# Final GNN layer: when the output row indices are staged on the Activation queue, and how far the Pool scatters trail the gathers

A Trainium2 kernel in raw Bass, reviewed for correctness before it was run.

## The reference

~~~python
import numpy as np
import jax
import jax.numpy as jnp
def _softmax(x, axis=-1):
    return jax.nn.softmax(x, axis=axis)
def _gelu(x):
    return jax.nn.gelu(x, approximate=True)
def _silu(x):
    return jax.nn.silu(x)
def _sigmoid(x):
    return jax.nn.sigmoid(x)
def _layernorm(x, axis=-1, eps=1e-05):
    m = jnp.mean(x, axis=axis, keepdims=True)
    v = jnp.var(x, axis=axis, keepdims=True)
    return (x - m) / jnp.sqrt(v + eps)
def _scatter_add(tgt, idx, src, axis=0):
    return tgt.at[idx].add(src)
def _segment_sum(src, seg, n):
    return jax.ops.segment_sum(src, seg, n)
kernel_name = 'mk_gnn_resnorm_d4_gnn_r64_a272b0'
def setup_inputs(seed: int=0):
    np.random.seed(seed)
    _w = jnp.asarray
    def _rec_inputs():
        import jax
        import jax.numpy as jnp
        _gk = jax.random.key(seed)
        x = -0.0001006 + 1 * jax.random.normal(jax.random.fold_in(_gk, 1), (100000, 48), jnp.float32)
        src = jax.random.randint(jax.random.fold_in(_gk, 2), (50000,), 0, 100000, jnp.int32)
        dst = jax.random.randint(jax.random.fold_in(_gk, 3), (50000,), 0, 100000, jnp.int32)
        _o = jnp.argsort(dst, stable=True)
        src = src[_o]
        dst = dst[_o]
        edge_attr_48 = -4.21973e-05 + 0.999841 * jax.random.normal(jax.random.fold_in(_gk, 12), (50000, 48), jnp.float32)
        edge_type_8 = jax.random.randint(jax.random.fold_in(_gk, 13), (50000,), 0, 8, jnp.int32)
        edge_weight = jax.random.uniform(jax.random.fold_in(_gk, 14), (50000,), jnp.float32, 0.0, 1)
        edge_weight1 = jax.random.uniform(jax.random.fold_in(_gk, 15), (50000, 1), jnp.float32, 0.0, 1)
        return (x, src, dst, edge_attr_48, edge_type_8, edge_weight, edge_weight1)
    x, src, dst, edge_attr_48, edge_type_8, edge_weight, edge_weight1 = _rec_inputs()
    def _L0_gnn_setup():
        import jax, jax.numpy as jnp
        import numpy as np
        N_NODES = 100000
        N_EDGES = 25000
        D_FEAT = 48
        key = jax.random.key(seed)
        k1, k2, k3, k4 = jax.random.split(key, 4)
        node_feat = jax.random.normal(k1, (N_NODES, D_FEAT), dtype=jnp.float32)
        edge_feat = jax.random.normal(k2, (N_EDGES, D_FEAT), dtype=jnp.float32)
        src = jax.random.randint(k3, (N_EDGES,), 0, N_NODES, dtype=jnp.int32)
        dst = jax.random.randint(k4, (N_EDGES,), 0, N_NODES, dtype=jnp.int32)
        eps = jnp.zeros((1,), dtype=jnp.float32)
        return {'node_feat': node_feat, 'edge_feat': edge_feat, 'src': src, 'dst': dst, 'eps': eps}
    _L0_gnn_all = _L0_gnn_setup()
    _L0_gnn_in = {k: v for k, v in _L0_gnn_all.items() if k in ('eps',)}
    del _L0_gnn_all
    def _L1_gnn_setup():
        import jax, jax.numpy as jnp
        import numpy as np
        K = 10
        ALPHA = 0.1
        N_NODES = 100000
        N_EDGES = 25000
        D_FEAT = 48
        key = jax.random.key(seed)
        k1, k2, k3, k4 = jax.random.split(key, 4)
        feat = jax.random.normal(k1, (N_NODES, D_FEAT), dtype=jnp.float32)
        edge_weight = jax.random.uniform(k2, (N_EDGES,), dtype=jnp.float32)
        src = jax.random.randint(k3, (N_EDGES,), 0, N_NODES, dtype=jnp.int32)
        dst = jax.random.randint(k4, (N_EDGES,), 0, N_NODES, dtype=jnp.int32)
        return {'feat': feat, 'edge_weight': edge_weight, 'src': src, 'dst': dst}
    _L1_gnn_all = _L1_gnn_setup()
    _L1_gnn_in = {k: v for k, v in _L1_gnn_all.items() if k in ()}
    del _L1_gnn_all
    def _L2_gnn_setup():
        import jax, jax.numpy as jnp
        import numpy as np
        N_NODES = 50000
        N_EDGES = 25000
        IN_FEAT = 48
        OUT_FEAT = 48
        NUM_RELS = 8
        key = jax.random.key(seed)
        ks = jax.random.split(key, 9)
        s1 = float(np.sqrt(2.0) * np.sqrt(6.0 / (IN_FEAT + IN_FEAT)))
        s2 = float(np.sqrt(2.0) * np.sqrt(6.0 / (IN_FEAT + OUT_FEAT)))
        return {'inputs': jax.random.normal(ks[0], (N_NODES, IN_FEAT), dtype=jnp.float32), 'norm': jax.random.uniform(ks[1], (N_EDGES, 1), dtype=jnp.float32), 'weight1': jax.random.uniform(ks[2], (NUM_RELS, IN_FEAT, IN_FEAT), jnp.float32, -s1, s1), 'weight2': jax.random.uniform(ks[3], (NUM_RELS, IN_FEAT, OUT_FEAT), jnp.float32, -s2, s2), 'bias1': jax.random.normal(ks[4], (IN_FEAT,), dtype=jnp.float32) * 0.1, 'bias2': jax.random.normal(ks[5], (OUT_FEAT,), dtype=jnp.float32) * 0.1, 'src': jax.random.randint(ks[6], (N_EDGES,), 0, N_NODES, dtype=jnp.int64) if jax.config.jax_enable_x64 else jax.random.randint(ks[6], (N_EDGES,), 0, N_NODES).astype(jnp.int32), 'dst': jax.random.randint(ks[7], (N_EDGES,), 0, N_NODES).astype(jnp.int32), 'rel_type': jax.random.randint(ks[8], (N_EDGES,), 0, NUM_RELS).astype(jnp.int32)}
    _L2_gnn_all = _L2_gnn_setup()
    _L2_gnn_in = {k: v for k, v in _L2_gnn_all.items() if k in ('weight1', 'weight2', 'bias1', 'bias2')}
    del _L2_gnn_all
    def _L3_gnn_setup():
        import jax, jax.numpy as jnp
        import numpy as np
        N_NODES = 100000
        N_EDGES = 25000
        IN_FEAT = 48
        OUT_FEAT = 48
        key = jax.random.key(seed)
        k_h, k_src, k_dst, k_tw, k_tb, k_pw, k_pb = jax.random.split(key, 7)
        lim = 1.0 / np.sqrt(IN_FEAT)
        return {'h': jax.random.normal(k_h, (N_NODES, IN_FEAT), dtype=jnp.float32), 'theta_w': jax.random.uniform(k_tw, (OUT_FEAT, IN_FEAT), jnp.float32, -lim, lim), 'theta_b': jax.random.uniform(k_tb, (OUT_FEAT,), jnp.float32, -lim, lim), 'phi_w': jax.random.uniform(k_pw, (OUT_FEAT, IN_FEAT), jnp.float32, -lim, lim), 'phi_b': jax.random.uniform(k_pb, (OUT_FEAT,), jnp.float32, -lim, lim), 'src': jax.random.randint(k_src, (N_EDGES,), 0, N_NODES, dtype=jnp.int64), 'dst': jax.random.randint(k_dst, (N_EDGES,), 0, N_NODES, dtype=jnp.int64)}
    _L3_gnn_all = _L3_gnn_setup()
    _L3_gnn_in = {k: v for k, v in _L3_gnn_all.items() if k in ('theta_w', 'theta_b', 'phi_w', 'phi_b')}
    del _L3_gnn_all
    return {'x': x, 'src': src, 'dst': dst, 'edge_attr_48': edge_attr_48, 'edge_type_8': edge_type_8, 'edge_weight': edge_weight, 'edge_weight1': edge_weight1, 'L0_gnn_eps': _L0_gnn_in['eps'], 'L2_gnn_weight1': _L2_gnn_in['weight1'], 'L2_gnn_weight2': _L2_gnn_in['weight2'], 'L2_gnn_bias1': _L2_gnn_in['bias1'], 'L2_gnn_bias2': _L2_gnn_in['bias2'], 'L3_gnn_theta_w': _L3_gnn_in['theta_w'], 'L3_gnn_theta_b': _L3_gnn_in['theta_b'], 'L3_gnn_phi_w': _L3_gnn_in['phi_w'], 'L3_gnn_phi_b': _L3_gnn_in['phi_b']}
def reference(x, src, dst, edge_attr_48, edge_type_8, edge_weight, edge_weight1, L0_gnn_eps, L2_gnn_weight1, L2_gnn_weight2, L2_gnn_bias1, L2_gnn_bias2, L3_gnn_theta_w, L3_gnn_theta_b, L3_gnn_phi_w, L3_gnn_phi_b):
    import jax
    import jax.numpy as jnp
    def _L0_gnn_ref(node_feat, edge_feat, src, dst, eps):
        import jax, jax.numpy as jnp
        import numpy as np
        N_NODES = 100000
        N_EDGES = 25000
        D_FEAT = 48
        m = jax.nn.relu(node_feat[src] + edge_feat)
        neigh = jax.ops.segment_sum(m, dst, num_segments=N_NODES)
        return (1.0 + eps[0]) * node_feat + neigh
    def _L1_gnn_ref(feat, edge_weight, src, dst):
        import jax, jax.numpy as jnp
        import numpy as np
        K = 10
        ALPHA = 0.1
        N_NODES = 100000
        N_EDGES = 25000
        D_FEAT = 48
        n = feat.shape[0]
        feat_0 = feat
        def step(f, _):
            msg = f[src] * edge_weight[:, None]
            agg = jax.ops.segment_sum(msg, dst, num_segments=n)
            f = (1.0 - ALPHA) * agg + ALPHA * feat_0
            return (f, None)
        out, _ = jax.lax.scan(step, feat, None, length=K)
        return out
    def _L2_gnn_ref(inputs, norm, weight1, weight2, bias1, bias2, src, dst, rel_type):
        import jax, jax.numpy as jnp
        import numpy as np
        N_NODES = 50000
        N_EDGES = 25000
        IN_FEAT = 48
        OUT_FEAT = 48
        NUM_RELS = 8
        h1 = jax.nn.relu(jnp.einsum('ni,rij->nrj', inputs, weight1) + bias1)
        h2 = jnp.einsum('nrj,rjo->nro', h1, weight2)
        msg = h2[src, rel_type] * norm
        agg = jax.ops.segment_sum(msg, dst, num_segments=inputs.shape[0])
        return jax.nn.relu(agg + bias2)
    def _L3_gnn_ref(h, theta_w, theta_b, phi_w, phi_b, src, dst):
        import jax, jax.numpy as jnp
        import numpy as np
        N_NODES = 100000
        N_EDGES = 25000
        IN_FEAT = 48
        OUT_FEAT = 48
        phi_all = h @ phi_w.T + phi_b
        diff = h[dst] - h[src]
        e = diff @ theta_w.T + theta_b + phi_all[src]
        out = jax.ops.segment_max(e, dst, num_segments=N_NODES)
        out = jnp.where(jnp.isneginf(out), 0.0, out)
        return out
    x = _layernorm(x + _L0_gnn_ref(x, edge_attr_48, src, dst, L0_gnn_eps), axis=-1)
    x = _layernorm(x + _L1_gnn_ref(x, edge_weight, src, dst), axis=-1)
    x = _layernorm(x + _L2_gnn_ref(x, edge_weight1, L2_gnn_weight1, L2_gnn_weight2, L2_gnn_bias1, L2_gnn_bias2, src, dst, edge_type_8), axis=-1)
    x = _layernorm(x + _L3_gnn_ref(x, L3_gnn_theta_w, L3_gnn_theta_b, L3_gnn_phi_w, L3_gnn_phi_b, src, dst), axis=-1)
    return x
_drawn_inputs = setup_inputs
def setup_inputs(seed=0):
    import zlib
    import numpy as np
    out = dict(_drawn_inputs(seed))
    spreads = {}
    factors = {'edge_weight': 3.487, 'L2_gnn_bias1': 2.819}
    for name, (base, spread) in spreads.items():
        noise = np.random.default_rng([zlib.crc32(name.encode()), seed]).standard_normal(out[name].shape)
        drawn = base * np.exp(spread * noise) if base else spread * noise
        out[name] = jnp.asarray(drawn.astype(out[name].dtype))
    for name, factor in factors.items():
        out[name] = (out[name] * factor).astype(out[name].dtype)
    return out
~~~

## The kernel before

This version passed the check below.

Parts that the change does not touch are left out, as marked.

~~~python
import concourse.bass as bass
from concourse import mybir
from contextlib import ExitStack
F32, I32 = mybir.dt.float32, mybir.dt.int32
ALU, ACT, AX = mybir.AluOpType, mybir.ActivationFunctionType, mybir.AxisListType
N, E, F, R = 100000, 50000, 48, 8
P, T = 128, 4
GE = P * T
U = 4
NG = -(-E // (GE * U)) * U
NT = NG // U
EP = NG * GE
NC = (NG + 2) * T
RC = R * F // P
XW = F + 1
ROWS, CHUNKS = 39, 20
PG = NG // CHUNKS
assert PG * CHUNKS == NG and CHUNKS % 2 == 0
REST = N - P * ROWS * CHUNKS
RP, RR = 32, REST // 32
ZW = 1920
assert EP * F // P % ZW == 0
LN_EPS, ALPHA, STEPS = 1e-5, 0.1, 10
FAR = float(1 << 23)
LOW = 3.0e38
def wait(eng, sem, value):
    if not isinstance(value, int) or value > 0:
        eng.wait_ge(sem, value)
class Chain:
# ... lines 30 to 41 left out
class Scope(ExitStack):
# ... lines 43 to 45 left out
    def sem(self, name):
        self.made.append(self.enter_context(self.nc.semaphore(name)))
# ... lines 48 to 58 left out
def gnn(nc, a, out):
    ctx = ExitStack()
    with ctx:
        def sb(name, shape, dt=F32):
            return ctx.enter_context(nc.sbuf_tensor(name, shape, dt))
        def pair(name, shape, dt=F32):
            return [sb(f"{name}{b}", shape, dt) for b in range(2)]
        def sem(name):
            return ctx.enter_context(nc.semaphore(name))
        def sems(name):
            return [sem(f"{name}{b}") for b in range(2)]
        def dram(name, shape, dt=F32):
            return nc.dram_tensor(name, shape, dt, kind="Internal").ap()
# ... lines 72 to 98 left out
        posi = sb("posi", [P, NC], I32)
        outi = sb("outi", [P, NC], I32)
        idx2 = sb("idx2", [P, NC], I32)
        idxk = sb("idxk", [P, NC], I32)
# ... lines 103 to 108 left out
        XD = sb("XD", [P, NG * T * F])
        def xd(g):
            return XD[:, bass.ds(g * (T * F), T * F)].rearrange("p (t f) -> p t f", f=F)
        def col(ap, g):
            return ap[:, bass.ds(g * T, T)]
        def rows(table, g, base=0):
# ... lines 115 to 119 left out
        with ExitStack() as scope:
            xin = [scope.enter_context(nc.sbuf_tensor(f"xin{b}", [P, ROWS, XW], F32)) for b in range(2)]
            dr = scope.enter_context(nc.sbuf_tensor("dr", [NG, GE], I32))
            dp = scope.enter_context(nc.sbuf_tensor("dp", [NG, GE], I32))
            keepr = scope.enter_context(nc.sbuf_tensor("keepr", [NG, GE], F32))
            penr = scope.enter_context(nc.sbuf_tensor("penr", [NG, GE], F32))
# ... lines 126 to 134 left out
            with nc.Block() as block:
# ... lines 136 to 177 left out
                def _(dve):
# ... lines 179 to 190 left out
                    dc.then(nc.vector.tensor_scalar(t1[:, :], t1[:, :], FAR, None, ALU.mult))
                    dc.then(nc.vector.tensor_tensor(outi[:, :], t1[:, :], dst[:, :], ALU.add))
                    dc.then(nc.vector.tensor_scalar(t2[:, :], dst[:, :], float(XW), float(F), ALU.mult, ALU.add))
                    dc.then(nc.vector.tensor_tensor(posi[:, :], t1[:, :], t2[:, :], ALU.add))
# ... lines 195 to 207 left out
        with ExitStack() as scope:
            def sc(name, shape, dt=F32):
                return scope.enter_context(nc.sbuf_tensor(name, shape, dt))
# ... lines 211 to 224 left out
            with nc.Block() as block:
# ... lines 226 to 252 left out
                def _(act):
                    def root(n, p, r, src_t, scale):
                        act.wait_ge(s_nvar, n + 1)
                        nc.scalar.activation(ns[0:p, 0:r], src_t[0:p, 0:r], ACT.Sqrt, bias=lneps[0:p, :], scale=scale).then_inc(s_nstd, 1)
# ... lines 257 to 259 left out
                    def work(n, p, r):
                        square(n * 2, p, r)
                        root(n * 4, p, r, nu, c2[0:p, :])
                        root(n * 4 + 1, p, r, nv, (1 + ALPHA) ** 2)
                        square(n * 2 + 1, p, r)
                        root(n * 4 + 2, p, r, nu, 1.0 / F)
                        root(n * 4 + 3, p, r, nv, 1.0 / F)
                    def stage(i, b):
                        w = PG * T
                        wait(act, s_pos[b], i * 16 * w)
                        nc.scalar.copy(pidx[b][:, :], posi[:, bass.ds((i * 2 + b) * w, w)]).then_inc(s_pstage, 1)
                        nc.scalar.copy(pval[b][:, :], ef[:, bass.ds((i * 2 + b) * w, w)]).then_inc(s_pstage, 1)
                    stage(0, 0)
                    stage(0, 1)
# ... lines 274 to 342 left out
        def slots(name, shape, dt=F32, n=U, scope=ctx):
            return [scope.enter_context(nc.sbuf_tensor(f"{name}{s}", shape, dt)) for s in range(n)]
# ... lines 345 to 350 left out
        psT = [ctx.enter_context(nc.psum_tensor(f"psT{b}", [F, GE], F32)) for b in range(2)]
        psR = [ctx.enter_context(nc.psum_tensor(f"psR{b}", [P, T, F], F32)) for b in range(2)]
        psH = [ctx.enter_context(nc.psum_tensor(f"psH{q}", [P, GE], F32)) for q in range(RC)]
        psM = ctx.enter_context(nc.psum_tensor("psM", [F, GE], F32))
        def slot(ap, t):
            return ap.rearrange("f (p t) -> f p t", t=T)[:, :, t]
        def keep_row(r, g):
            return rows_dram[r:r + 1, bass.ds(g * GE, GE)].to_broadcast([F, GE])
        def turns(eng, body, n=NT):
            for s in range(U):
                body(0, s)
            with eng.Fori(1, n) as i:
                for s in range(U):
                    body(i, s)
        def back(i, s, n):
            return (i, s - n) if s >= n else (i - 1, s - n + U)
        def flat(rows_sb):
# ... lines 368 to 389 left out
        with Scope(nc) as scope:
# ... lines 391 to 394 left out
            ld, lq = (scope.enter_context(nc.sbuf_tensor(n, [P, T, F], F32)) for n in ("ld", "lq"))
            lm, lu, lv, lr, lw, ls = (scope.enter_context(nc.sbuf_tensor(n, [P, T], F32)) for n in ("lm", "lu", "lv", "lr", "lw", "ls"))
# ... lines 397 to 402 left out
            with nc.Block() as block:
                @block.sync
                def _(sp):
# ... lines 406 to 420 left out
                    def body(i, s):
                        load(i, s)
                        if not (isinstance(i, int) and s < 1):
                            store(*back(i, s, 1))
                        if not (isinstance(i, int) and s < 3):
                            store_x1(*back(i, s, 3))
                    turns(sp, body)
                    store(NT - 1, U - 1)
                    for s in range(1, U):
                        store_x1(NT - 1, s)
                    for b in range(2):
                        for done in (s_s1, s_s2, s_s3, s_x1):
                            sp.wait_ge(done[b], 16 * NG // 2)
                @block.scalar
                def _(act):
                    def stage(i, s):
                        g = i * U + s
                        wait(act, s_g[s], i * 32 * T)
                        nc.scalar.copy(ib[s][:, 0:T], col(src, g)).then_inc(s_stage, 1)
                        nc.scalar.copy(ib[s][:, T:2 * T], col(dstc, g)).then_inc(s_stage, 1)
                    def root(s_in, n, s_done, to, of, scale):
                        act.wait_ge(s_in, n + 1)
                        nc.scalar.activation(to[:, :], of[:, :], ACT.Sqrt, bias=lneps[:, :], scale=scale).then_inc(s_done, 1)
                    def body(i, s):
# ... lines 445 to 448 left out
                        nc.scalar.activation(act0[b][:, :, :], msg[b][:, :, :], ACT.Relu).then_inc(s_relu, 1)
                        nc.scalar.copy(col(posf, g), gb[s][:, :, F]).then_inc(s_posf, 1)
                        root(s_lvar, g * 3, s_lstd, ls, lu, c2[:, :])
                        if not (isinstance(i, int) and s < 1):
                            root(s_evar, g - 1, s_estd, es, eu, 1.0 / F)
                        root(s_lvar, g * 3 + 1, s_lstd, ls, lv, (1 + ALPHA) ** 2)
                        root(s_lvar, g * 3 + 2, s_lstd, ls, lu, 1.0 / F)
                    stage(0, 0)
                    stage(0, 1)
                    turns(act, body)
                    root(s_evar, NG - 1, s_estd, es, eu, 1.0 / F)
                @block.gpsimd
                def _(pool):
# ... lines 462 to 487 left out
                def _(dve):
# ... lines 489 to 503 left out
                    def body(i, s):
                        g, b = i * U + s, s % 2
                        first = isinstance(i, int) and s < 1
                        lone.turn(g)
                        dve.wait_ge(s_g[s], (i + 1) * 32 * T)
# ... lines 509 to 513 left out
                        nc.vector.tensor_reduce(lu[:, :], lq[:, :, :], AX.X, ALU.add).then_inc(s_lvar, 1)
                        if not first:
                            run_end(*back(i, s, 1))
                        dve.wait_ge(s_lvar, g * 3 + 1)
                        dve.wait_ge(s_lstd, g * 3 + 1)
# ... lines 519 to 525 left out
                        nc.vector.tensor_tensor(x1s[b][:, :, :], ld[:, :, :], mid(lr[:, :], T), ALU.mult).then_inc(s_x1s, 1)
                        if not first:
                            run_end_x1(*back(i, s, 1))
                        dve.wait_ge(s_lstd, g * 3 + 2)
                        dve.wait_ge(s_x1s, g + 1)
# ... lines 531 to 548 left out
                    turns(dve, body)
                    run_end(NT - 1, U - 1)
                    run_end_x1(NT - 1, U - 1)
        step_e, held = dram("step_e", (EP + 1, XW)), dram("held", (EP, F))
        again = layer[1][0:EP + 1, :]
# ... lines 554 to 565 left out
        SUM = layer1.enter_context(nc.sbuf_tensor("SUM", [P, NG * T * F], F32))
        W = NG * T
# ... lines 568 to 595 left out
        def turns_of(eng, counted):
            return eng.value_load(counted[0:1, 0:1], min_val=0, max_val=NT - 2) + 2
        def compact(k, at, weight, dst_f, turns_in, region, q_out, idx_out, w_out):
            keep_in = rows_dram[0:1, :] if k == 0 else keep_list[0]
            with Scope(nc) as scope:
# ... lines 601 to 607 left out
                small = [scope.enter_context(nc.sbuf_tensor(f"sm{k}_{j}", [P, 1], F32)) for j in range(2)]
                line = [scope.enter_context(nc.sbuf_tensor(f"ln{k}_{j}", [1, NG], F32)) for j in range(4)]
                cnt_f = scope.enter_context(nc.sbuf_tensor(f"cnt{k}", [1, 1], F32))
                sidx = [scope.enter_context(nc.sbuf_tensor(f"sidx{k}_{s}", [P, T], I32)) for s in range(U)]
                sval = [scope.enter_context(nc.sbuf_tensor(f"sval{k}_{s}", [P, T * T], F32)) for s in range(U)]
                (s_dma, s_flag, s_back, s_cc, s_rank, s_pe, s_def, s_rec, s_sl) = (
                    scope.sem(f"k{k}_{n}") for n in ("dma", "flag", "back", "cc", "rank", "pe", "def", "rec", "sl"))
                s_kl = scope.sem(f"k{k}_kl")
                s_done = scope.sem(f"k{k}_done")
# ... lines 617 to 626 left out
                with nc.Block() as block:
# ... lines 628 to 720 left out
                    def _(act):
                        act.wait_ge(s_rank, 2)
                        n = NT if turns_in is None else turns_of(act, turns_in)
                        def stage(i, s):
                            g = i * U + s
                            wait(act, s_sc[s], i * 16 * T)
                            nc.scalar.copy(sidx[s][:, :], col(posi, g)).then_inc(s_stage, 1)
                            nc.scalar.copy(sval[s][:, :], recs[:, bass.ds(g * T * T, T * T)]).then_inc(s_stage, 1)
                        turns(act, stage, n)
                    @block.gpsimd
                    def _(pool):
                        bound = pool.to_reg(EP)
                        pool.wait_ge(s_rec, 32)
                        pool.wait_ge(s_rank, 2)
                        n = NT if turns_in is None else turns_of(pool, turns_in)
                        def put(i, s):
                            g = i * U + s
# ... lines 738 to 747 left out
        def steps(tag, turns_in, keep, w, idx, runs, acc, tail=None, q_in=None, q_table=None):
            with Scope(nc) as scope:
# ... lines 750 to 757 left out
                s_stage, s_msg, s_cols, s_scan, s_rows, s_rb, s_acc, s_two, s_tail = (
                    se(n) for n in ("stage", "msg", "cols", "scan", "rows", "rb", "acc", "two", "tail"))
                reads = 2 * T if q_table is not None else T
                def loaded(eng):
                    return NT if turns_in is None else turns_of(eng, turns_in)
                def acc_rows(g):
                    return acc[:, bass.ds(g * (T * F), T * F)]
                with nc.Block() as block:
                    @block.sync
                    def _(sp):
                        n = loaded(sp)
                        m = n * U
                        def one(k, source, target, mode):
# ... lines 771 to 774 left out
                            def store(i, s):
                                g, b = i * U + s, s % 2
                                if target is not None:
                                    sp.wait_ge(s_rb, k * m + g + 1)
                                    sp.dma_start(target[bass.ds(g * GE, GE), :].rearrange("(p t) f -> p t f", t=T), rb[b][:, :, 0:width]).then_inc(s_rst[b], 16)
# ... lines 780 to 783 left out
                            def body(i, s):
                                load(i, s)
                                if not (isinstance(i, int) and s < 2):
                                    store(*back(i, s, 2))
                            turns(sp, body, n)
                            store(n - 1, U - 2)
                            store(n - 1, U - 1)
                            if mode in ("first", "end"):
                                for b in range(2):
                                    sp.wait_ge(s_ast[b], n * 32)
                            if target is not None:
                                for b in range(2):
                                    sp.wait_ge(s_rst[b], (k + 1) * n * 32)
# ... lines 797 to 799 left out
                    def _(act):
                        n = loaded(act)
                        m = n * U
                        def one(k, source, target, mode):
                            def stage(i, s):
                                wait(act, s_g[s], (k * n + i) * 16 * reads)
                                nc.scalar.copy(ib[s][:, 0:T], col(idx, i * U + s)).then_inc(s_stage, 1)
                            def body(i, s):
                                g, b = i * U + s, s % 2
                                stage(i + (s + 2) // U, (s + 2) % U)
                                if tail is not None:
                                    act.wait_ge(s_g[s], (k * n + i + 1) * 16 * reads)
                                    nc.scalar.copy(col(tail, g), gb[s][:, :, F]).then_inc(s_tail, 1)
                                act.wait_ge(s_rows, k * m + g + 1)
                                if target is not None:
                                    wait(act, s_rst[b], (k * n + i) * 32 + s // 2 * 16)
                                wait(act, s_acc, k * m + g - 1)
                                if q_in is not None:
                                    nc.scalar.copy(rb[b][:, :, F], col(q_in, g))
                                nc.scalar.copy(rb[b][:, :, 0:F], psR[b][:, :, :]).then_inc(s_rb, 1)
                            wait(act, s_stage, k * (m + 2))
                            stage(0, 0)
# ... lines 822 to 825 left out
                    def _(pool):
                        n = loaded(pool)
                        m = n * U
                        def one(k, source, target, mode):
                            def body(i, s):
                                g = i * U + s
                                wait(pool, s_msg, k * m + g - U + 1)
                                if tail is not None:
                                    wait(pool, s_tail, k * m + g - U + 1)
                                pool.wait_ge(s_stage, k * (m + 2) + g + 1)
                                pool.sem_inc(pool_turn, 1)
                                for ins in gather(s, source, XW if source is step_e else F):
                                    ins.then_inc(s_g[s], 16)
                                if q_table is not None:
                                    for t in range(T):
                                        nc.gpsimd.indirect_dma_start(
# ... lines 842 to 866 left out
                    def _(dve):
                        n = loaded(dve)
                        m = n * U
                        def one(k, source, target, mode):
# ... lines 871 to 880 left out
                            def body(i, s):
                                g, b = i * U + s, s % 2
                                at_g = k * m + g
                                first = isinstance(i, int) and s < 1
                                dve.wait_ge(s_g[s], (k * n + i + 1) * 16 * reads)
                                wait(dve, s_cols, at_g - 1)
                                nc.vector.tensor_tensor(msg[b][:, :, :], gb[s][:, :, 0:F], mid(col(w, g), T), ALU.mult).then_inc(s_msg, 1)
                                if mode == "first":
                                    nc.vector.tensor_scalar(xd(g), xd(g), 1 + ALPHA, None, ALU.mult).then_inc(s_two, 1)
                                if not first:
                                    epilogue(*back(i, s, 1))
                                dve.wait_ge(s_cols, at_g + 1)
                                dve.wait_ge(s_kb[s], (k * n + i + 1) * 16)
# ... lines 894 to 953 left out
        with Scope(nc) as scope:
# ... lines 955 to 959 left out
            with nc.Block() as block:
# ... lines 961 to 972 left out
                def _(act):
                    n = turns_of(act, count[0])
                    def stage(i, s):
                        wait(act, s_g[s], i * 16 * T)
                        nc.scalar.copy(ib[s][:, 0:T], col(src, i * U + s)).then_inc(s_stage, 1)
                    turns(act, stage, n)
                @block.gpsimd
# ... lines 980 to 998 left out
        with Scope(nc) as scope:
# ... lines 1000 to 1004 left out
            with nc.Block() as block:
                @block.sync
                def _(sp):
                    def body(i, s):
                        g = i * U + s
                        wait(sp, s_add, g - U + 1)
                        sp.dma_start(flat(hb[s]), rows(held, g)).then_inc(s_h[s], 16)
                        if not (isinstance(i, int) and s < 3):
                            store(*back(i, s, 3))
                    def store(i, s):
                        g = i * U + s
# ... lines 1016 to 1018 left out
                    for s in range(1, U):
                        store(NT - 1, s)
                    for b in range(2):
                        sp.wait_ge(s_st[b], NT * 32)
                @block.scalar
                def _(act):
                    def stage(i, s):
                        wait(act, s_g[s], i * 16 * T)
                        nc.scalar.copy(ib[s][:, 0:T], col(dst, i * U + s)).then_inc(s_stage, 1)
                    def body(i, s):
                        stage(i + (s + 2) // U, (s + 2) % U)
# ... lines 1030 to 1059 left out
        with Scope(nc) as scope:
# ... lines 1061 to 1064 left out
            mw = scope.enter_context(nc.sbuf_tensor("mw", [F, GE], F32))
# ... lines 1066 to 1070 left out
            with nc.Block() as block:
                @block.sync
                def _(sp):
# ... lines 1074 to 1085 left out
                    def body(i, s):
                        load(i, s)
                        if not isinstance(i, int):
                            store(i - 1, s)
                    turns(sp, body)
                    for s in range(U):
                        store(NT - 1, s)
                    for b in range(2):
                        sp.wait_ge(s_x3[b], 16 * NG // 2)
                @block.scalar
                def _(act):
                    def stage(i, s):
                        wait(act, s_g[s], i * 16 * T)
                        nc.scalar.copy(ib[s][:, 0:T], col(idx2, i * U + s)).then_inc(s_stage, 1)
                    def root(g):
                        act.wait_ge(s_var, g + 1)
                        nc.scalar.activation(es[:, :], eu[:, :], ACT.Sqrt, bias=lneps[:, :], scale=1.0 / F).then_inc(s_std, 1)
                    def body(i, s):
# ... lines 1104 to 1106 left out
                        wait(act, s_h, RC * (g - 1))
                        nc.scalar.copy(xT[b][:, :], psT[b][:, :]).then_inc(s_xT, 1)
                        for q in range(RC):
                            act.wait_ge(s_h, RC * g + q + 1)
                            wait(act, s_hm, RC * (g - 1) + q + 1)
                            nc.scalar.activation(h1[q][:, :], psH[q][:, :], ACT.Relu, bias=bias1[:, q:q + 1]).then_inc(s_h1, 1)
                        if not (isinstance(i, int) and s < 2):
                            root(g - 2)
                    stage(0, 0)
                    stage(0, 1)
                    turns(act, body)
                    root(NG - 2)
                    root(NG - 1)
                @block.gpsimd
                def _(pool):
# ... lines 1122 to 1130 left out
                def _(pe):
# ... lines 1132 to 1144 left out
                    def body(i, s):
# ... lines 1146 to 1149 left out
                        to_columns(psT[b], gb[s]).then_inc(s_cols, 1)
                        if not (isinstance(i, int) and s < 1):
                            second(*back(i, s, 1))
                        pe.wait_ge(s_xT, g + 1)
                        for q in range(RC):
                            wait(pe, s_h1, RC * (g - 1) + q + 1)
                            nc.tensor.matmul(psH[q][:, :], w1[:, q * P:(q + 1) * P], xT[b][:, :], start=True, stop=True).then_inc(s_h, 1)
                        if not (isinstance(i, int) and s < 1):
                            sums(*back(i, s, 1))
                    turns(pe, body)
                    second(NT - 1, U - 1)
                    sums(NT - 1, U - 1)
                @block.vector
                def _(dve):
                    epi = Chain(dve, s_epi, 5)
                    def epilogue(i, s):
                        g = i * U + s
                        epi.turn(g)
                        dve.wait_ge(s_rows, g + 1)
                        nc.vector.tensor_tensor(ey[:, :, :], psR[s % 2][:, :, :], bias2[:, :].unsqueeze(1).to_broadcast([P, T, F]), ALU.add).then_inc(s_sum, 1)
                        dve.wait_ge(s_sum, g + 1)
                        epi.then(nc.vector.scalar_tensor_tensor(out=ey[:, :, :], in0=ey[:, :, :], scalar=0.0, in1=xd(g), op0=ALU.max, op1=ALU.add))
                        last_norm(dve, epi, s_var, s_std, g)
                        nc.vector.tensor_tensor(xd(g), ed[:, :, :], mid(er[:, :], T), ALU.mult).then_inc(s_xd, 1)
                        epi.last()
                    def add_up(i, s):
                        g, b = i * U + s, s % 2
                        first = isinstance(i, int) and g == 0
                        dve.wait_ge(s_m, g + 1)
                        dve.wait_ge(s_nb[s], (i + 1) * 16)
                        wait(dve, s_scan, g)
                        nc.vector.tensor_tensor(mw[:, :], psM[:, :], nb[s][:, :], ALU.mult).then_inc(s_mw, 1)
                        dve.wait_ge(s_mw, g + 1)
                        dve.wait_ge(s_kb[s], (i + 1) * 16)
                        wait(dve, s_rows, g - 1)
                        start = 0.0 if first else scan[1 - b][:, GE - 1:GE]
                        nc.vector.tensor_tensor_scan(scan[b][:, :], kb[s][:, :], mw[:, :], start, ALU.mult, ALU.add).then_inc(s_scan, 1)
                    def body(i, s):
                        g, b = i * U + s, s % 2
                        if not (isinstance(i, int) and s < 1):
                            add_up(*back(i, s, 1))
                        dve.wait_ge(s_tb[s], (i + 1) * 16)
                        wait(dve, s_m, g - 1)
                        for q in range(RC):
                            dve.wait_ge(s_h1, RC * g + q + 1)
                            nc.vector.scalar_tensor_tensor(out=hm[b][q][:, :], in0=tb[s][:, :], scalar=rel[:, q:q + 1], in1=h1[q][:, :], op0=ALU.is_equal, op1=ALU.mult).then_inc(s_hm, 1)
                        if not (isinstance(i, int) and s < 2):
                            epilogue(*back(i, s, 2))
                    turns(dve, body)
                    add_up(NT - 1, U - 1)
                    epilogue(NT - 1, U - 2)
                    epilogue(NT - 1, U - 1)
        with Scope(nc) as scope:
            dT, xT = slots("dT", [F, GE], n=2, scope=scope), slots("xT3", [F, GE], n=2, scope=scope)
            xdb, xo = (slots(n, [P, T, F], scope=scope) for n in ("xdb3", "xo"))
            ob = slots("ob", [P, T], I32, scope=scope)
            psD = psH[0][0:F, :]
            s_g, s_kb, s_o = ([sem(f"d_{n}{s}") for s in range(U)] for n in ("g", "kb", "o"))
            (s_stage, s_own, s_cols, s_dcols, s_xT, s_dT, s_e, s_scan, s_rows, s_sum, s_epi, s_xo, s_var, s_std,
             s_obs) = (scope.sem(f"d_{n}") for n in ("stage", "own", "cols", "dcols", "xT", "dT", "e", "scan", "rows", "sum",
                                               "epi", "xo", "var", "std", "obs"))
            with nc.Block() as block:
                @block.sync
                def _(sp):
                    def load(i, s):
                        g = i * U + s
                        wait(sp, s_scan, g - U + 1)
                        sp.dma_start(kb[s][:, :], keep_row(1, g)).then_inc(s_kb[s], 16)
                    turns(sp, load)
                @block.scalar
                def _(act):
                    def stage(i, s):
                        wait(act, s_g[s], i * 16 * T)
                        nc.scalar.copy(ib[s][:, 0:T], col(idx2, i * U + s)).then_inc(s_stage, 1)
                    def root(g):
                        act.wait_ge(s_var, g + 1)
                        nc.scalar.activation(es[:, :], eu[:, :], ACT.Sqrt, bias=lneps[:, :], scale=1.0 / F).then_inc(s_std, 1)
                    def body(i, s):
                        g, b = i * U + s, s % 2
                        stage(i + (s + 2) // U, (s + 2) % U)
                        wait(act, s_dcols, g - U + 1)
                        wait(act, s_sum, g - U + 1)
                        nc.scalar.copy(xdb[s][:, :, :], xd(g)).then_inc(s_own, 1)
                        wait(act, s_o[s], i * 16 * T)
                        nc.scalar.copy(ob[s][:, :], col(outi, g)).then_inc(s_obs, 1)
                        act.wait_ge(s_cols, g + 1)
                        wait(act, s_e, g - 1)
                        nc.scalar.copy(xT[b][:, :], psT[b][:, :]).then_inc(s_xT, 1)
                        act.wait_ge(s_dcols, g + 1)
                        wait(act, s_rows, g - 1)
                        nc.scalar.copy(dT[b][:, :], psD).then_inc(s_dT, 1)
                        if not (isinstance(i, int) and s < 2):
                            root(g - 2)
                    stage(0, 0)
                    stage(0, 1)
                    turns(act, body)
                    root(NG - 2)
                    root(NG - 1)
                @block.gpsimd
                def _(pool):
                    bound = pool.to_reg(N - 1)
                    def fetch(i, s):
                        g = i * U + s
                        wait(pool, s_cols, g - U + 1)
                        pool.wait_ge(s_stage, g + 1)
                        pool.sem_inc(pool_turn, 1)
                        for ins in gather(s, layer[3], F):
                            ins.then_inc(s_g[s], 16)
                    def scatter(i, s):
                        g = i * U + s
                        pool.wait_ge(s_xo, g + 1)
                        pool.wait_ge(s_obs, g + 1)
                        pool.sem_inc(pool_turn, 1)
                        for t in range(T):
                            nc.gpsimd.indirect_dma_start(
                                out=out, out_offset=bass.IndirectOffsetOnAxis(ap=ob[s][:, t:t + 1], axis=0),
                                in_=xo[s][:, t, :], in_offset=None, bounds_check=bound, oob_is_err=False).then_inc(s_o[s], 16)
                    def body(i, s):
                        fetch(i, s)
                        if not (isinstance(i, int) and s < 3):
                            scatter(*back(i, s, 3))
                    turns(pool, body)
                    for s in range(1, U):
                        scatter(NT - 1, s)
                    for s in range(U):
                        pool.wait_ge(s_o[s], NT * 16 * T)
                @block.tensor
                def _(pe):
                    def total(i, s):
                        g, b = i * U + s, s % 2
                        pe.wait_ge(s_dT, g + 1)
                        pe.wait_ge(s_scan, g + 1)
                        wait(pe, s_sum, g - 1)
                        pe.sem_inc(pe_turn, 1)
                        for t in range(T):
                            nc.tensor.matmul(psR[b][:, t, :], slot(scan[b], t), ident[0:F, 0:F], start=True, stop=False)
                            last = nc.tensor.matmul(psR[b][:, t, :], slot(dT[b], t), theta[:, :], start=False, stop=True)
                        last.then_inc(s_rows, 1)
                    def body(i, s):
                        g, b = i * U + s, s % 2
                        pe.wait_ge(s_own, g + 1)
                        wait(pe, s_dT, g)
                        pe.sem_inc(pe_turn, 1)
                        to_columns(psD, xdb[s]).then_inc(s_dcols, 1)
                        pe.wait_ge(s_g[s], (i + 1) * 16 * T)
                        wait(pe, s_xT, g - 1)
                        pe.sem_inc(pe_turn, 1)
                        to_columns(psT[b], gb[s]).then_inc(s_cols, 1)
                        if not (isinstance(i, int) and s < 1):
                            total(*back(i, s, 1))
                        pe.wait_ge(s_xT, g + 1)
                        wait(pe, s_scan, g)
                        pe.sem_inc(pe_turn, 1)
                        nc.tensor.matmul(psM[:, :], pmt[:, :], xT[b][:, :], start=True, stop=True).then_inc(s_e, 1)
                    turns(pe, body)
                    total(NT - 1, U - 1)
                @block.vector
                def _(dve):
                    epi = Chain(dve, s_epi, 5)
                    def epilogue(i, s):
                        g = i * U + s
                        epi.turn(g)
                        dve.wait_ge(s_rows, g + 1)
                        epi.then(nc.vector.tensor_tensor(ey[:, :, :], psR[s % 2][:, :, :], bias3[:, :].unsqueeze(1).to_broadcast([P, T, F]), ALU.add))
                        nc.vector.tensor_tensor(ey[:, :, :], ey[:, :, :], xdb[s][:, :, :], ALU.add).then_inc(s_sum, 1)
                        dve.wait_ge(s_sum, g + 1)
                        last_norm(dve, epi, s_var, s_std, g)
                        wait(dve, s_o[s], i * 16 * T)
                        nc.vector.tensor_tensor(xo[s][:, :, :], ed[:, :, :], mid(er[:, :], T), ALU.mult).then_inc(s_xo, 1)
                        epi.last()
                    def body(i, s):
                        g, b = i * U + s, s % 2
                        first = isinstance(i, int) and s < 1
                        dve.wait_ge(s_e, g + 1)
                        dve.wait_ge(s_kb[s], (i + 1) * 16)
                        wait(dve, s_rows, g - 1)
                        wait(dve, s_scan, g)
                        start = 0.0 if first else scan[1 - b][:, GE - 1:GE]
                        nc.vector.tensor_tensor_scan(scan[b][:, :], kb[s][:, :], psM[:, :], start, ALU.add, ALU.max).then_inc(s_scan, 1)
                        if not (isinstance(i, int) and s < 2):
                            epilogue(*back(i, s, 2))
                    turns(dve, body)
                    epilogue(NT - 1, U - 2)
                    epilogue(NT - 1, U - 1)
def kernel(**inputs):
    import numpy as np
    import concourse.bacc as bacc
    from concourse.bass_utils import run_bass_kernel_spmd
    given = {k: np.ascontiguousarray(np.asarray(v)) for k, v in inputs.items()}
    def padded(v, n, fill):
        return np.concatenate([v, np.full((n - v.shape[0],) + v.shape[1:], fill, v.dtype)])
    def columns(v, fill):
        return np.ascontiguousarray(padded(v, NC * P, fill).reshape(NG + 2, P, T).transpose(1, 0, 2).reshape(P, NC))
    dst = given["dst"]
    arrays = {
# ... lines 1345 to 1356 left out
        "bias1": np.ascontiguousarray(np.tile(given["L2_gnn_bias1"], R).reshape(RC, P).T),
# ... lines 1358 to 1366 left out
    aps = {k: nc.dram_tensor(f"in_{k}", v.shape, mybir.dt.from_np(v.dtype), kind="ExternalInput").ap() for k, v in arrays.items()}
    out = nc.dram_tensor("out", (N, F), F32, kind="ExternalOutput").ap()
# ... lines 1369 to 1372 left out
~~~

## The change

In the last layer's pipeline, the output row numbers for a group are now copied into `ob` two groups later, beside the square root of that group's normalisation. Within a body they no longer sit in front of the transposes' evacuation, so there the Activation queue does not wait for an old scatter before it feeds the matmuls. The Pool queue now scatters a group one full turn, four groups, after its gather instead of three. The first turn therefore only gathers and each later trip scatters the same slot of the previous turn, which gives a finished row block more time to be ready before Pool waits for it.

~~~diff
--- before.py
+++ after.py
@@ -1229,23 +1229,26 @@
                         stage(i + (s + 2) // U, (s + 2) % U)
                         wait(act, s_dcols, g - U + 1)
                         wait(act, s_sum, g - U + 1)
                         nc.scalar.copy(xdb[s][:, :, :], xd(g)).then_inc(s_own, 1)
-                        wait(act, s_o[s], i * 16 * T)
-                        nc.scalar.copy(ob[s][:, :], col(outi, g)).then_inc(s_obs, 1)
                         act.wait_ge(s_cols, g + 1)
                         wait(act, s_e, g - 1)
                         nc.scalar.copy(xT[b][:, :], psT[b][:, :]).then_inc(s_xT, 1)
                         act.wait_ge(s_dcols, g + 1)
                         wait(act, s_rows, g - 1)
                         nc.scalar.copy(dT[b][:, :], psD).then_inc(s_dT, 1)
                         if not (isinstance(i, int) and s < 2):
+                            number(*back(i, s, 2))
                             root(g - 2)
+                    def number(i, s):
+                        wait(act, s_o[s], i * 16 * T)
+                        nc.scalar.copy(ob[s][:, :], col(outi, i * U + s)).then_inc(s_obs, 1)
                     stage(0, 0)
                     stage(0, 1)
                     turns(act, body)
-                    root(NG - 2)
-                    root(NG - 1)
+                    for s in range(U - 2, U):
+                        number(NT - 1, s)
+                        root((NT - 1) * U + s)
                 @block.gpsimd
                 def _(pool):
                     bound = pool.to_reg(N - 1)
                     def fetch(i, s):
@@ -1265,12 +1268,12 @@
                                 out=out, out_offset=bass.IndirectOffsetOnAxis(ap=ob[s][:, t:t + 1], axis=0),
                                 in_=xo[s][:, t, :], in_offset=None, bounds_check=bound, oob_is_err=False).then_inc(s_o[s], 16)
                     def body(i, s):
                         fetch(i, s)
-                        if not (isinstance(i, int) and s < 3):
-                            scatter(*back(i, s, 3))
+                        if not isinstance(i, int):
+                            scatter(i - 1, s)
                     turns(pool, body)
-                    for s in range(1, U):
+                    for s in range(U):
                         scatter(NT - 1, s)
                     for s in range(U):
                         pool.wait_ge(s_o[s], NT * 16 * T)
                 @block.tensor
~~~

## The check

The check is the build for the chip, then a run in the instruction-level simulator with its race detector on. The run must end, and the outputs must be finite and agree with the reference within bounds. The ways it can end:

A. it passes
B. a data race: two accesses to the same memory (SBUF, PSUM or DRAM) that nothing orders, a PSUM bank conflict among them
C. a semaphore race: a wait that different increments can meet, or an increment or clear that is not ordered with a wait and can change what the wait sees
D. deadlock or hang: instructions wait on each other for ever, whether the build finds the cycle, the simulator stops, or the run times out
E. NaN or inf turns up in an output or on the way
F. wrong values: finite, but they differ from the reference by more than the check allows
G. a read of memory that was never written or still holds another tile's data, or an access out of bounds
H. the build refuses the kernel: no space, an operand or instruction that the hardware rules do not allow, or a check of the builder such as low-precision accumulation
I. the chip stops the program with an error

## The review, before the run

With E = 50000, GE = 512 and U = 4, NG is 100 and NT is 25. Write g for the group number.

**Deadlock, the main risk.** Pool now runs fetch(g), scatter(g-4), fetch(g+1).
- scatter(g-4) needs `s_xo` ≥ g-3 and `s_obs` ≥ g-3. These come from epilogue(g-4) in Vector body g-2 and number(g-4) in Activation body g-2.
- Those bodies need gathers only up to g-2, and gather g is already issued.
- fetch(g) needs `s_stage` ≥ g+1, which stage(g) supplies in Activation body g-2, before that body's number call.
- number(g-2) in Activation body g waits for scatter(g-6), which Pool issues in body g-2. That scatter needs epilogue(g-6) and number(g-6), both from bodies g-4.
- root(g-2) now stands behind number(g-2), so epilogue(g-2) depends on scatter(g-6). It already did through `wait(dve, s_o[s], i * 16 * T)`.
- Every Pool wait traced here is met from an earlier body, so there is no cycle through Pool.

**Tail.** Pool finishes its turns with scatter(NT-2, 3).
- number(NT-1, 2) and number(NT-1, 3) wait for `s_o` ≥ 24·64 = 1536. scatter(NT-2, 2) and scatter(NT-2, 3) supply that inside Pool's last turn.
- Pool then issues scatter(NT-1, 0..3) and waits for 25·64 = 1600 per slot.

**Counts.**
- number: two calls in the first turn (s = 2, 3 give groups 0 and 1), four per trip over 24 trips, and two in the tail. That is 100, in group order, so `s_obs` ≥ g+1 names the right copy.
- scatter: none in the first turn, 24·4 in the loop and 4 after it. That is 100, each slot exactly once per turn.
- root: the tail gives `(NT - 1) * U + s` = 98 and 99, as before.

**`ob[s]`.** Activation writes it and the scatter's index read uses it. `wait(act, s_o[s], i * 16 * T)` uses the i returned by `back`, so rewriting for g waits until all four DMAs of g-4 have landed. Scatter waits on `s_obs`. The slot and column agree, since number uses its own `i * U + s` for `outi`.

**`xo[s]`.** Vector writes it after its own `s_o` wait, and scatter reads it after `s_xo`. Four slots suffice: xo(g) is written in Vector body g+2, and scatter(g-4) is issued right after fetch(g).

**`s_o[s]` as a semaphore.** The next scatter on a slot follows both number and epilogue of that group. Each of those has already waited for the slot's previous total, so no later increment can satisfy an older wait. The DMA skill page asks for one semaphore per in-flight slot, and this keeps to that.

**Orderings that might have been borrowed from the moved waits.**
- Reuse of `gb[s]` rests on fetch's own `s_cols` wait, and `ib[s]` on `s_g`.
- `xdb[s]` rests on `s_dcols` and `s_sum`.
- `xT` rests on `s_e`, and `dT` on `s_rows`.
- psT, psD, psM and psR keep their waits on `s_xT`, `s_dT`, `s_scan` and `s_sum`.
- None of these used the old place of the `s_o` wait or the scatter distance of three.

**DRAM.** Gathers read `layer[3]` and scatters write `out`. Neighbouring scatters were already unordered before the change. Row uniqueness comes from the unchanged `outi`, and repeated rows go out of bounds and are dropped.

**Python and registers.** `number` is defined after `body` but before `turns(act, body)` runs, so the closure resolves. At i = 1, `(i - 1) * 16 * T` is a register wait for zero, which passes. `scatter(i - 1, s)` is the form already used as `store(i - 1, s)` in the layer before. Slice offsets stay inside NC.

**Numerics.** The arithmetic is untouched.

The least trust belongs to the Activation number/root pair against Pool's later scatter, because a distance too long there would hang. The slack is two groups, as worked out above.

A 93%, B 2%, C 1%, D 2%, E 0.3%, F 0.7%, G 0.3%, H 0.5%, I 0.2%.
Forecast: A.

## The result

The version passed the check.

## Which parts matter

Each of these was run through the same check:

- the change without its part at lines 1233 to 1234 (from `wait(act, s_o[s], i * 16 * T)`) of the kernel before: passed the check
- the change without its part at lines 1246 to 1247 (from `root(NG - 2)`) of the kernel before: deadlocked ("DeadlockException: Deadlock detected! / simulate(): machine quiescent with 5 timeline(s) still parked — deadlock: /   core 0 I-12958: parked on SemWait { wait: SyncWait { sync_type: semaphore, id: 200, ant_name: Some("d_obs"), wait_mode: sem_ge_imm, wait_value: Some(99), wait_reg: None }, receive_overhead_ns: 8 }")

## Why

**The counts across the new tail.** E = 50000, GE = 512 and U = 4 give NG = 100 and NT = 25. The scalar body calls `number(*back(i, s, 2))` twice in the first turn and four times in each of the 24 trips of the loop, which makes 98 calls. The tail, `for s in range(U - 2, U):`, adds groups 98 and 99.

The run that kept the old tail shows how much those two calls matter. In code order the Activation tail comes first and the Pool tail after it. Without the new tail, Activation ends with `s_obs` at 98. Pool's `scatter(NT - 1, 2)` is group 24·4 + 2 = 98 and stands at `pool.wait_ge(s_obs, g + 1)`. The simulator named `d_obs` with wait value 99. Pool waited for an increment that nothing left in Activation's code could give.

Pool's own tail has the same duty. The loop now scatters `scatter(i - 1, s)`, so the last turn's four slots all remain for `for s in range(U):`. With the old `range(1, U)`, `s_o[0]` would stop at 24·64 = 1536 and the final wait for 1600 would hang (not run).

**No cycle between Pool and Activation.**
- Pool issues fetch(g) and then scatter(g-4).
- That scatter needs number(g-4) and root(g-4) from Activation body g-2, and epilogue(g-4) from Vector body g-2. Those bodies need gathers only up to g-2, which Pool has already issued.
- In the other direction, `wait(act, s_o[s], i * 16 * T)` inside number(g-2) stands in Activation body g and needs scatter(g-6). Pool issues that in body g-2, after a fetch whose `stage` copy was made in Activation body g-4.

Each wait traced here is met from an earlier body.

**Reuse of `ob[s]`.** `number` takes slot, trip and column from the pair that `back` returns. Its wait therefore asks for all four scatters of the slot's previous group before the copy overwrites `ob[s]`. With the body's own i and s, groups 0 and 1 would never be copied, and each `s_obs` count from the body would come with a copy two groups later than the one its scatter needs (not run).

**When scatter may read `ob[s]`.** `s_obs` orders this directly. The run that kept the old lines 1233 to 1234 as well made two copies per group, so `s_obs` ran ahead and its wait no longer marked the second copy, nor, from group 3 on, the first. That run still passed.

A second path explains this. number(g) precedes root(g) on the Activation queue, `last_norm` is given `s_std`, and scatter waits for `s_xo`. Both copies also write the same values. That path is read from the code and partly rests on `last_norm`, whose body is left out.

That run shows too that removing the early copy is not needed for the check. It puts the wait for scatter(g-4) in Activation body g. Pool issues that scatter after fetch(g), whose stage was done in body g-2, so there is still no cycle.

**What is not settled.** The Pool distance was never reverted alone. By reading, a distance of three would also be acyclic (not run). No timing is shown, so whether the change speeds anything up is open.

## On a chip

The simulator pass leaves open the real timing of the Pool-issued scatters and whether the looser pacing helps. The Trainium skill's "DMA: Bandwidth & Descriptors" says that data has landed only once the full count has arrived, and the `s_o` waits ask for whole totals of 64 per slot before the slot's next scatter can be issued, so the reuse of `ob` and `xo` does not rest on simulator timing. Nothing shown is a run on a chip.

## The review in hindsight

The forecast was right. Two steps decided it: following the Pool and Activation waits in both directions until each landed on an earlier body, and counting `number` calls as two, plus four per trip over 24 trips, plus two. The run with the old tail confirmed the second step exactly, since it stopped at the wait for 99 that the review's count would give for a tail without `number`.

One point is unclear, in the closing remark: "a distance too long there would hang. The slack is two groups, as worked out above." Two is the slack for a longer lag of `number` or a shorter Pool distance, where scatter(g-4) needs bodies g-2 while Pool has issued gathers up to g. For a Pool distance that is too long, the edge is `pool.wait_ge(s_stage, g + 1)`. number(g-2) in Activation body g waits for a scatter whose fetch was staged in body g-4, which leaves four groups (counted from the code, not run). The verdict is not affected.

For the index copy before the scatter the review named no order but `s_obs`. The copy precedes `root` of its own group on the Activation queue, in the new place as in the old, and this gives a second path through `s_std` and `s_xo`, which would explain why the run with both copies passed.

## What to carry to other kernels

When a step moves to a later point of a software pipeline, recount its calls over the first turn, the loop and the tail, on the producer and on the consumer. Leaving the old tail in place here lost two increments and stopped the kernel at the first group that needed one of them. When a consumer's distance changes, follow its waits in both directions to the group they need and check that each is older than the work it blocks. A run that passes with a part left out shows that this check does not need the part, and no more.
